# A change to a kernel

A Trainium2 kernel in Tile for eight cores. Each change is traced through the code before it is run; then its result is given, and at the end why.

## The inputs

From the reference program:

~~~python
kernel_name = 'mk_xattn_ffn_d2_seqx_r8_4420fe'
~~~

The reference program's inputs, by name, type and shape, before any split over the cores:

~~~text
x: bfloat16 [2, 256, 512]
ctx_4096: bfloat16 [2, 512, 512]
L0_xattn_x1_scale: bfloat16 [1]
L0_xattn_x1_zp: bfloat16 [1]
L0_xattn_x2_scale: bfloat16 [1]
L0_xattn_x2_zp: bfloat16 [1]
L0_ffn_c1_w: bfloat16 [16, 512]
L0_ffn_c2_w: bfloat16 [1792, 16]
L0_ffn_w1: bfloat16 [1792, 512]
L0_ffn_w2t: bfloat16 [1792, 512]
L1_xattn_Wq: bfloat16 [512, 4096]
L1_xattn_bq: bfloat16 [4096]
L1_xattn_Wkv: bfloat16 [512, 2048]
L1_xattn_bkv: bfloat16 [2048]
L1_xattn_Wo: bfloat16 [4096, 512]
L1_xattn_bo: bfloat16 [512]
L1_ffn_route_w: bfloat16 [8, 512]
L1_ffn_A: bfloat16 [8, 16, 512]
L1_ffn_Bw: bfloat16 [8, 512, 16]
~~~

## The kernel

This version passes the check below.

~~~python
import numpy as np
import concourse.bass as bass
from concourse import mybir
from concourse.masks import make_identity
F32 = mybir.dt.float32
F16 = mybir.dt.float16
BF16 = mybir.dt.bfloat16
ALU = mybir.AluOpType
ACTF = mybir.ActivationFunctionType
AX = mybir.AxisListType
MAGIC = 12582912.0
EPS = 1e-5
RSQ = ACTF.Abs_reciprocal_sqrt
GROUPS = [list(range(8))]
def input_shard_spec():
    eight = ("core_a", "core_b", "hbm")
    return {
        "x": ("core_a", ("core_b", "hbm"), None),
        "L1_xattn_Wq": (None, eight),
        "L1_xattn_bq": (eight,),
    }
def kernel(tc, ins, outs):
    nc = tc.nc
    out = outs[0]
    with (
        tc.sbuf_pool(name="w", bufs=1) as wp,
        tc.sbuf_pool(name="a", bufs=1) as ap_,
        tc.sbuf_pool(name="r", bufs=3) as rp,
        tc.psum_pool(name="ps", bufs=1) as pp,
    ):
        with tc.manual_schedule():
            last = body(tc, nc, ins, wp, ap_, rp, pp)
        full = out[:, :, :].rearrange("b s n -> (b s) n").rearrange("(r p) n -> p r n", p=64)
        for i, eng in enumerate((nc.sync, nc.scalar)):
            eng.dma_start(out=full[:, :, i * 256 : (i + 1) * 256], in_=last[i][:])
def body(tc, nc, ins, wp, ap_, rp, pp):
    def mm_bank(shape=(128, 512), dt=F32, name="mm"):
        return pp.tile(list(shape), dt, name=name, tag="mm", bufs=4)
    def pt_bank(shape, dt, name="pt"):
        return pp.tile(list(shape), dt, name=name, tag="pt", bufs=2)
    def o_bank(shape, dt=F32, name="o"):
        return pp.tile(list(shape), dt, name=name, tag="o", bufs=1)
    def sb(shape, dt, name):
        return ap_.tile(list(shape), dt, name=name)
    x = ins["x"]
    ctx = ins["ctx_4096"]
    sc = sb([128, 4], BF16, "sc")
    xn = sb([64, 512], BF16, "xn")
    nc.sync.dma_start(out=xn[:], in_=x[0])
    def load_scalar(eng, i, nme):
        eng.dma_start(
            out=sc[:, i : i + 1],
            in_=ins["L0_xattn_" + nme][:].rearrange("(o f) -> o f", o=1).to_broadcast([128, 1]),
        )
    load_scalar(nc.scalar, 0, "x1_scale")
    load_scalar(nc.scalar, 2, "x2_scale")
    load_scalar(nc.gpsimd, 1, "x1_zp")
    load_scalar(nc.gpsimd, 3, "x2_zp")
    c1d = sb([32, 512], BF16, "c1d")
    nc.vector.memset(c1d[:], 0.0)
    nc.scalar.dma_start(out=c1d[0:16], in_=ins["L0_ffn_c1_w"][:, :])
    wz = sb([128, 512], F16, "wz")
    nc.vector.memset(wz[:], 0.0)
    dum = o_bank([128, 512], F32, "dum")
    def keep_warm(n):
        for _ in range(n):
            nc.tensor.matmul(dum[:], lhsT=wz[:, 0:128], rhs=wz[:], start=True, stop=True)
    TA, TB = (0, 3), (3, 7)
    w2src = ins["L0_ffn_w2t"][:, :].rearrange("(h t p) n -> p h t n", p=128, h=2)
    w2 = {}
    for pc, (t0, t1) in enumerate((TA, TB)):
        for h in range(2):
            w2[pc, h] = wp.tile([128, t1 - t0, 512], BF16, name=f"w2_{pc}{h}")
    def load_w2(pc, h):
        t0, t1 = (TA, TB)[pc]
        nc.sync.dma_start(out=w2[pc, h][:], in_=w2src[:, h, t0:t1, :])
    load_w2(0, 0)
    pid = nc.sync.partition_id()
    bsel = pid // 4
    ctxn = sb([128, 4, 512], BF16, "ctxn")
    ctxT = [wp.tile([128, 4, 512], BF16, name=f"ctxT{i}") for i in range(2)]
    nc.sync.dma_start(out=ctxn[:], in_=ctx[bass.ds(bsel, 1)].rearrange("b (k p) n -> p (b k) n", p=128))
    c2n = sb([128, 14, 16], BF16, "c2n")
    nc.sync.dma_start(out=c2n[:], in_=ins["L0_ffn_c2_w"][:, :].rearrange("(p t) r -> p t r", t=14))
    w1T = wp.tile([128, 4, 1792], BF16, name="w1T")
    nc.sync.dma_start_transpose(out=w1T[:], in_=ins["L0_ffn_w1"][:, :])
    for pc, h in ((1, 0), (1, 1), (0, 1)):
        load_w2(pc, h)
    wk = wp.tile([128, 4, 128], BF16, name="wk")
    wv = wp.tile([128, 4, 128], BF16, name="wv")
    wkv = ins["L1_xattn_Wkv"][:, :].rearrange("(k p) n -> p k n", p=128)
    nc.sync.dma_start(out=wk[:], in_=wkv[:, :, bass.ds(pid * 128, 128)])
    ctxo = sb([128, 4, 512], BF16, "ctxo")
    nc.sync.dma_start(out=ctxo[:], in_=ctx[bass.ds(1 - bsel, 1)].rearrange("b (k p) n -> p (b k) n", p=128))
    nc.sync.dma_start(out=wv[:], in_=wkv[:, :, bass.ds(pid * 128 + 1024, 128)])
    bkv = ins["L1_xattn_bkv"]
    bk = sb([128, 1], BF16, "bk")
    bv = sb([128, 1], BF16, "bv")
    bq = sb([128, 4], BF16, "bq")
    bo = sb([128, 4], BF16, "bo")
    wq = [wp.tile([128, 4, 256], BF16, name=f"wq{i}") for i in range(2)]
    wqsrc = ins["L1_xattn_Wq"][:, :].rearrange("(k p) n -> p k n", p=128)
    with nc.allow_non_contiguous_dma(reason="small bias columns"):
        nc.sync.dma_start(out=bk[:], in_=bkv[bass.ds(pid * 128, 128)].rearrange("(p o) -> p o", o=1))
        nc.sync.dma_start(out=bv[:], in_=bkv[bass.ds(pid * 128 + 1024, 128)].rearrange("(p o) -> p o", o=1))
        nc.sync.dma_start(out=bq[:], in_=ins["L1_xattn_bq"][:].rearrange("(h p) -> p h", p=128))
    nc.sync.dma_start(out=wq[0][:], in_=wqsrc[:, :, 0:256])
    apid = nc.scalar.partition_id()
    absel = apid // 4
    vpid = nc.vector.partition_id()
    vbsel = vpid // 4
    ones16 = sb([128, 128], F16, "ones16")
    nc.vector.memset(ones16[:], 1.0 / 512.0)
    mhalf = sb([64, 1], F32, "mhalf")
    nc.vector.memset(mhalf[:], -0.5)
    epst = sb([128, 1], F32, "epst")
    nc.vector.memset(epst[:], EPS)
    warm = sb([128, 1], F32, "warm")
    nc.scalar.activation(warm[:], epst[:], RSQ)
    id16 = sb([128, 128], F16, "id16")
    make_identity(nc, id16[:])
    idb = sb([128, 128], BF16, "idb")
    make_identity(nc, idb[:])
    st = sb([64, 6], F32, "st")
    nc.vector.bn_stats(st[:], xn[:])
    mv = sb([64, 2], F32, "mv")
    nc.vector.bn_aggr(mv[:], st[:])
    rs1 = sb([64, 1], F32, "rs1")
    nc.vector.tensor_scalar(mv[:, 1:2], mv[:, 1:2], EPS, None, ALU.add)
    nc.gpsimd.tensor_tensor(rs1[:], mv[:, 1:2], mhalf[:], ALU.pow)
    c2d = sb([128, 14, 64], BF16, "c2d")
    nc.gpsimd.memset(c2d[:], 0.0)
    nc.gpsimd.tensor_copy(c2d[:, :, 0:16], c2n[:])
    nc.gpsimd.tensor_copy(c2d[:, :, 32:48], c2n[:])
    scf = sb([128, 2], F32, "scf")
    nc.vector.tensor_copy(scf[:], sc[:, 0:2])
    s1, z1 = scf[:, 0:1], scf[:, 1:2]
    is1 = sb([128, 1], F32, "is1")
    nc.vector.reciprocal(is1[:], s1)
    u1 = sb([64, 512], F32, "u1")
    nc.vector.tensor_scalar(u1[:], xn[:], mv[:, 0:1], rs1[:], ALU.subtract, ALU.mult)
    scf2 = sb([128, 2], F32, "scf2")
    nc.vector.tensor_copy(scf2[:], sc[:, 2:4])
    s2, z2 = scf2[:, 0:1], scf2[:, 1:2]
    is2 = sb([128, 1], F32, "is2")
    nc.vector.reciprocal(is2[:], s2)
    nz2 = sb([128, 128], F16, "nz2")
    nc.vector.tensor_scalar(nz2[:], ones16[:], z2, -512.0, ALU.mult, ALU.mult)
    s12 = sb([128, 1], F32, "s12")
    nc.vector.tensor_mul(s12[:], s1, s2)
    nc.vector.tensor_scalar(u1[:], u1[:], is1[0:64], z1[0:64], ALU.mult, ALU.add)
    nc.vector.tensor_scalar(u1[:], u1[:], MAGIC, MAGIC, ALU.add, ALU.max)
    q1n = sb([64, 512], F16, "q1n")
    nc.vector.tensor_scalar(q1n[:], u1[:], MAGIC + 255.0, MAGIC, ALU.min, ALU.subtract)
    keep_warm(3)
    xps = pt_bank([128, 4, 64], BF16, "xps")
    for k in range(4):
        nc.tensor.transpose(xps[:, k, :], xn[:, k * 128 : (k + 1) * 128], idb[0:64, 0:64])
    xT = sb([128, 4, 64], BF16, "xT")
    nc.scalar.copy(xT[:], xps[:])
    keep_warm(6)
    c1j = sb([32, 512], F32, "c1j")
    c1m = sb([32, 1], F32, "c1m")
    nc.scalar.activation(c1j[:], c1d[:], ACTF.Identity, scale=-1.0 / 512.0, accum_out=c1m[:])
    c1hl = sb([32, 2, 512], F16, "c1hl")
    u2 = [sb([128, 512], F32, f"u2_{k}") for k in range(4)]
    q2 = [sb([128, 512], F16, f"q2_{k}") for k in range(4)]
    nc.scalar.activation(c1j[:], c1d[:], ACTF.Identity, bias=c1m[:])
    nc.gpsimd.tensor_copy(c1hl[:, 0], c1j[:])
    nc.gpsimd.tensor_sub(c1hl[:, 1], c1j[:], c1hl[:, 0])
    for k in range(3):
        nc.scalar.activation(u2[k][:], ctxn[:, k], ACTF.Relu, bias=z2, scale=is2[:])
    nc.vector.tensor_scalar(u2[3][:], ctxn[:, 3], is2[:], z2, ALU.mult, ALU.add)
    q1ps = pt_bank([128, 4, 64], F16, "q1ps")
    for k in range(4):
        nc.tensor.transpose(q1ps[:, k, :], q1n[:, k * 128 : (k + 1) * 128], id16[0:64, 0:64])
    q1T = sb([128, 4, 64], F16, "q1T")
    nc.vector.tensor_scalar(q1T[:], q1ps[:], z1, None, ALU.subtract)
    c2T = sb([64, 1792], BF16, "c2T")
    c2v = c2T[:].rearrange("r (p t) -> r t p", t=14)
    c2ps = []
    for h in range(2):
        ps = mm_bank([64, 7, 128], BF16, "c2ps")
        for t in range(7):
            nc.tensor.transpose(ps[:, t, :], c2d[:, 7 * h + t, :], idb[:])
        c2ps.append(ps)
    def ctx_transposes(kk, src):
        cps = pt_bank([128, 2, 512], BF16, "cps")
        for k in range(2):
            for c in range(4):
                nc.tensor.transpose(
                    cps[:, k, c * 128 : (c + 1) * 128],
                    src[:, c, (2 * kk + k) * 128 : (2 * kk + k + 1) * 128], idb[:],
                )
        return cps
    x1ps = mm_bank([128, 4, 64], F32, "x1ps")
    for n in range(4):
        for k in range(4):
            nc.tensor.matmul(
                x1ps[:, n, :], lhsT=nz2[:], rhs=q1T[:, k, :], start=(n == 0 and k == 0), stop=False,
                skip_group_check=True,
            )
    c1T = sb([128, 2, 4, 64], F16, "c1T")
    nmag = sb([128, 1], F32, "nmag")
    nc.gpsimd.memset(nmag[:], -MAGIC)
    def round_in(k):
        if k == 3:
            nc.vector.tensor_scalar(u2[k][:], u2[k][:], 0.0, 255.0, ALU.max, ALU.min)
        else:
            nc.vector.tensor_scalar(u2[k][:], u2[k][:], 255.0, MAGIC, ALU.min, ALU.add)
    def round_out(k):
        if k == 1:
            nc.scalar.activation(q2[k][:], u2[k][:], ACTF.Identity, bias=nmag[:])
        elif k == 3:
            nc.vector.tensor_scalar(q2[k][:], u2[k][:], MAGIC, MAGIC, ALU.add, ALU.subtract)
        else:
            nc.vector.tensor_scalar(q2[k][:], u2[k][:], MAGIC, None, ALU.subtract)
    round_in(0)
    round_in(3)
    round_in(1)
    round_out(0)
    round_out(1)
    round_in(2)
    round_out(3)
    round_out(2)
    c1ps = mm_bank([128, 2, 4, 32], F16, "c1ps")
    for k in (0, 1, 3, 2):
        if k == 1:
            for j in range(2):
                for kk in range(4):
                    nc.tensor.transpose(c1ps[:, j, kk, :], c1hl[:, j, kk * 128 : (kk + 1) * 128], id16[0:32, 0:32])
        for n in range(4):
            nc.tensor.matmul(
                x1ps[:, n, :], lhsT=q2[k][:, n * 128 : (n + 1) * 128], rhs=q1T[:, k, :],
                start=False, stop=(k == 2), skip_group_check=True,
            )
    cps = [ctx_transposes(0, ctxn)]
    keep_warm(1)
    nc.scalar.copy(
        c1T[:].rearrange("p j k (d s) -> p (j k) d s", d=2),
        c1ps[:].rearrange("p j k s -> p (j k) s").unsqueeze(2).to_broadcast([128, 8, 2, 32]),
    )
    for h in range(2):
        nc.scalar.copy(c2v[:, 7 * h : 7 * h + 7, :], c2ps[h][:])
    nc.scalar.copy(ctxT[0][:, 0:2, :], cps[0][:])
    x1T = sb([128, 4, 64], F32, "x1T")
    nc.vector.scalar_tensor_tensor(x1T[:], x1ps[:], s12[:], xT[:], ALU.mult, ALU.add)
    xall = sb([128, 8, 4, 64], F16, "xall")
    rec = [wp.tile([128, 8, 64], F16, name=f"rec{h}") for h in range(4)]
    oall = [wp.tile([64, 8, 256], BF16, name=f"oall{i}") for i in range(2)]
    shared = [xall[:], *[r[:] for r in rec], *[o[:] for o in oall]]
    x1h = sb([128, 4, 64], F16, "x1h")
    nc.vector.tensor_copy(x1h[:], x1T[:])
    x1l = sb([128, 4, 64], F16, "x1l")
    nc.vector.tensor_sub(x1l[:], x1T[:], x1h[:])
    rps = o_bank([64, 64], F32, "rps")
    mps = pp.tile([128, 64], F32, name="mps", tag="acc", bufs=1)
    for j, xx, first, last in ((0, x1h, True, False), (1, x1h, False, False), (None, x1h, True, False), (0, x1l, False, True), (None, x1l, False, True)):
        for k in range(4):
            dst, w = (mps, ones16[:]) if j is None else (rps, c1T[:, j, k, :])
            nc.tensor.matmul(dst[:], lhsT=w, rhs=xx[:, k, :], start=(first and k == 0), stop=(last and k == 3))
    cps.append(ctx_transposes(1, ctxn))
    R = sb([64, 64], F16, "R")
    nc.vector.tensor_copy(R[:], rps[:])
    nc.vector.tensor_sub(R[32:64], rps[32:64], R[32:64])
    x1c = sb([128, 4, 64], F16, "x1c")
    nc.vector.tensor_tensor(x1c[:], x1T[:], mps[:].unsqueeze(1).to_broadcast([128, 4, 64]), ALU.subtract)
    sq1 = sb([128, 4, 64], BF16, "sq1")
    nc.scalar.activation(sq1[:], x1c[:], ACTF.Square)
    nc.scalar.copy(ctxT[0][:, 2:4, :], cps[1][:])
    inter = []
    for pc, (t0, t1) in enumerate((TA, TB)):
        it = mm_bank([128, (t1 - t0) * 128], F32, f"inter{pc}")
        for h in range(2):
            nc.tensor.matmul(
                it[h * 64 : (h + 1) * 64, :], lhsT=R[:],
                rhs=c2T[:, h * 896 + t0 * 128 : h * 896 + t1 * 128], start=True, stop=True,
            )
        inter.append(it)
    masks, bmax = [], []
    for pc, it in enumerate(inter):
        nb = it.shape[1] // 32
        bm = sb([128, nb], F32, f"bmax{pc}")
        nc.vector.tensor_reduce(bm[:], it[:].rearrange("p (b s) -> p b s", s=32), AX.X, ALU.max)
        bmax.append(bm)
    for pc, it in enumerate(inter):
        nb = it.shape[1] // 32
        mask = sb([128, nb, 32], F16, f"mask{pc}")
        nc.vector.tensor_tensor(
            mask[:], it[:].rearrange("p (b s) -> p b s", s=32), bmax[pc][:].unsqueeze(2).to_broadcast([128, nb, 32]),
            ALU.is_equal,
        )
        masks.append(mask)
    mTs = {}
    def mask_transposes(pc):
        t0, t1 = (TA, TB)[pc]
        mflat = masks[pc][:].rearrange("p b s -> p (b s)")
        mT = pt_bank([128, t1 - t0, 128], F16, "mT")
        for t in range(t1 - t0):
            nc.tensor.transpose(mT[:, t, :], mflat[:, t * 128 : (t + 1) * 128], id16[:])
        mTs[pc] = mT
    hp = [mm_bank([128, 7, 64], F32, "hps") for h in range(2)]
    def h_tiles(h, t0, t1):
        for t in range(t0, t1):
            for k in range(4):
                c = (7 * h + t) * 128
                nc.tensor.matmul(
                    hp[h][:, t, :], lhsT=w1T[:, k, c : c + 128], rhs=x1c[:, k, :],
                    start=(k == 0), stop=(k == 3),
                )
    h_tiles(0, 0, 4)
    vps = o_bank([128, 64], F32, "vps")
    for k in range(4):
        nc.tensor.matmul(vps[:], lhsT=ones16[:], rhs=sq1[:, k, :], start=(k == 0), stop=(k == 3))
    rs2 = sb([128, 64], F32, "rs2")
    nc.scalar.activation(rs2[:], vps[:], RSQ, bias=epst[:])
    h_tiles(0, 4, 7)
    h_tiles(1, 0, 4)
    mask_transposes(0)
    h_tiles(1, 4, 7)
    mask_transposes(1)
    G, Hs = {}, {}
    for h in range(2):
        Hs[h] = sb([128, 7, 64], F16, f"Hs{h}")
        rsb = rs2[:].unsqueeze(1).to_broadcast([128, 7, 64])
        nc.vector.scalar_tensor_tensor(Hs[h][:], hp[h][:], 0.0, rsb, ALU.max, ALU.mult)
        for pc in (h, 1 - h):
            t0, t1 = (TA, TB)[pc]
            g = sb([128, t1 - t0, 64], F16, f"G{pc}{h}")
            nc.vector.tensor_tensor(g[:], mTs[pc][:, :, h * 64 : (h + 1) * 64], Hs[h][:, t0:t1, :], ALU.mult)
            G[pc, h] = g
    fps = mm_bank([128, 4, 64], F32, "fps")
    for i, (pc, h) in enumerate(((0, 0), (1, 0), (1, 1), (0, 1))):
        nt = G[pc, h].shape[1]
        for t in range(nt):
            for n in range(4):
                nc.tensor.matmul(
                    fps[:, n, :], lhsT=w2[pc, h][:, t, n * 128 : (n + 1) * 128], rhs=G[pc, h][:, t, :],
                    start=(i == 0 and t == 0 and n == 0), stop=(i == 3 and t == nt - 1), skip_group_check=True,
                )
    with tc.collective(replica_groups=GROUPS, shared_outs=shared, sems=7) as cc:
        SCALE = 1.0 / float(np.sqrt(128.0))
        KT = wp.tile([128, 2, 512], F16, name="KT")
        V = wp.tile([128, 2, 4, 128], F16, name="V")
        bqs = sb([128, 4], F32, "bqs")
        def k_proj(i):
            kps = mm_bank(name="kps")
            for k in range(4):
                nc.tensor.matmul(kps[:], lhsT=wk[:, k, :], rhs=ctxT[i][:, k, :], start=(k == 0), stop=(k == 3))
            return kps
        def k_out(kps, bb):
            nc.scalar.activation(
                KT[:, bass.ds(bb, 1), :].rearrange("p b s -> p (b s)"), kps[:], ACTF.Identity, bias=bk[:]
            )
        def v_proj(i, vp=None, s0=0, s1=4):
            vp = vp or mm_bank([128, 4, 128], name="vp")
            for s in range(s0, s1):
                for k in range(4):
                    nc.tensor.matmul(
                        vp[:, s, :], lhsT=ctxT[i][:, k, s * 128 : (s + 1) * 128], rhs=wv[:, k, :],
                        start=(k == 0), stop=(k == 3),
                    )
            return vp
        def v_out(vp, bb):
            nc.vector.tensor_copy(
                V[:, bass.ds(bb, 1), :, :].rearrange("p b s d -> p (b s d)"), vp[:].rearrange("p s d -> p (s d)")
            )
        kps0 = k_proj(0)
        x2h = sb([128, 4, 64], F16, "x2h")
        nc.vector.tensor_add(x2h[:], fps[:], x1T[:])
        x2q = sb([128, 4, 64], BF16, "x2q")
        nc.scalar.activation(x2q[:], x2h[:], ACTF.Square)
        m3 = pp.tile([128, 64], F32, name="m3", tag="acc", bufs=1)[:]
        v3 = o_bank([128, 64], F32, "v3")[:]
        for k in range(4):
            nc.tensor.matmul(m3, lhsT=ones16[:], rhs=x2h[:, k, :], start=(k == 0), stop=(k == 3))
        for k in range(4):
            nc.tensor.matmul(v3, lhsT=ones16[:], rhs=x2q[:, k, :], start=(k == 0), stop=(k == 3))
        msq = sb([128, 64], F32, "msq")
        nc.scalar.activation(msq[:], m3, ACTF.Square)
        var3 = sb([128, 64], F32, "var3")
        nc.vector.tensor_sub(var3[:], v3, msq[:])
        x2c = sb([128, 4, 64], F32, "x2c")
        nc.vector.tensor_tensor(x2c[:], x2h[:], m3.unsqueeze(1).to_broadcast([128, 4, 64]), ALU.subtract)
        rs3 = sb([128, 64], F32, "rs3")
        nc.scalar.activation(rs3[:], var3[:], RSQ, bias=epst[:])
        xn3 = sb([128, 4, 64], F16, "xn3")
        nc.vector.tensor_tensor(xn3[:], x2c[:], rs3[:].unsqueeze(1).to_broadcast([128, 4, 64]), ALU.mult)
        inc = cc.remote_dma_broadcast_einops(xall[:], xn3[:], remote_sem=cc.sems[0], repeat="R p k t -> S p R k t")
        cc.wait_inc(cc.sems[0], inc, acquire=[xall[:]])
        cpo = [ctx_transposes(i, ctxo) for i in range(2)]
        nc.scalar.copy(ctxT[1][:, 0:2, :], cpo[0][:])
        nc.vector.tensor_copy(ctxT[1][:, 2:4, :], cpo[1][:])
        x2T = sb([128, 4, 64], F32, "x2T")
        nc.vector.tensor_add(x2T[:], fps[:], x1T[:])
        vp0 = v_proj(0)
        nc.scalar.activation(warm[:], rs3[:, 0:1], ACTF.Exp)
        wosrc = ins["L1_xattn_Wo"][:, :].rearrange("(r g p) n -> g p r n", p=128, g=4)
        wo = [wp.tile([128, 8, 512], BF16, name=f"wo{h}") for h in range(4)]
        an = sb([128, 512], BF16, "an")
        rn = sb([8, 512], BF16, "rn")
        bwn = sb([128, 8, 64], BF16, "bwn")
        nc.gpsimd.memset(wq[1][0:1, 0, 0:1], 0.0)
        nc.sync.dma_start(out=wq[1][:], in_=wqsrc[:, :, 256:512])
        nc.sync.dma_start(out=an[:], in_=ins["L1_ffn_A"][:, :, :].rearrange("e r d -> (e r) d"))
        nc.sync.dma_start(out=rn[:], in_=ins["L1_ffn_route_w"][:, :])
        nc.sync.dma_start(out=wo[0][:], in_=wosrc[0])
        nc.sync.dma_start(out=wo[1][:], in_=wosrc[1])
        nc.sync.dma_start(
            out=bwn[:], in_=ins["L1_ffn_Bw"][:, :, :].rearrange("e (p t) r -> p e (t r)", t=4)
        )
        with nc.allow_non_contiguous_dma(reason="small bias columns"):
            nc.sync.dma_start(out=bo[:], in_=ins["L1_xattn_bo"][:].rearrange("(h p) -> p h", p=128))
        nc.sync.dma_start(out=wo[2][:], in_=wosrc[2])
        nc.sync.dma_start(out=wo[3][:], in_=wosrc[3])
        k_out(kps0, absel)
        nc.vector.tensor_scalar(bqs[:], bq[:], SCALE, None, ALU.mult)
        v_out(vp0, vbsel)
        kps1 = k_proj(1)
        k_out(kps1, 1 - absel)
        means = {}
        accs = []
        mone = sb([128, 1], F32, "mone")
        nc.vector.memset(mone[:], -1.0)
        incs, QT, OT, units, pairs = {}, {}, {}, {}, {}
        def q_proj(h, k0=0, k1=4):
            if h == 0:
                for b in range(2):
                    QT[h, b] = mm_bank([128, 256], name="qps")
                    for k in range(4):
                        nc.tensor.matmul(
                            QT[h, b][:], lhsT=wq[0][:, k, 0:128], rhs=xall[:, 4 * b : 4 * b + 4, k, :],
                            start=(k == 0), stop=(k == 3),
                        )
                return
            if k0 == 0:
                QT[h] = mm_bank([128, 8, 64], name="qps")
            qps = QT[h]
            for k in range(k0, k1):
                nc.tensor.matmul(
                    qps[:], lhsT=wq[h // 2][:, k, (h % 2) * 128 : (h % 2 + 1) * 128], rhs=xall[:, :, k, :],
                    start=(k == 0), stop=(k == 3),
                )
        def q_out(h):
            if h == 0:
                for b in range(2):
                    qb = rp.tile([128, 256], F16, name=f"QTs{b}", bufs=1)
                    if b == 0:
                        nc.vector.tensor_scalar(qb[:], QT[h, b][:], bq[:, h : h + 1], SCALE, ALU.add, ALU.mult)
                    else:
                        nc.scalar.activation(qb[:], QT[h, b][:], ACTF.Identity, bias=bqs[:, h : h + 1], scale=SCALE)
                    QT[h, b] = qb[:]
                return
            q = rp.tile([128, 512], F16, name="QT", bufs=2)
            src = QT[h][:].rearrange("p r t -> p (r t)")
            nc.scalar.activation(q[:], src, ACTF.Identity, bias=bqs[:, h : h + 1], scale=SCALE)
            for b in range(2):
                QT[h, b] = q[:, b * 256 : (b + 1) * 256]
        def where(u):
            return u // 4, (u // 2) % 2, u % 2
        def stage_s(u):
            h, b, qt = where(u)
            sps = mm_bank(name="sps")
            nc.tensor.matmul(sps[:], lhsT=QT[h, b][:, qt * 128 : (qt + 1) * 128], rhs=KT[:, b, :], start=True, stop=True)
            units[u] = sps
        def stage_m(u):
            sps = units[u]
            nm = rp.tile([128, 1], F32, name="nm", bufs=4)
            nc.vector.tensor_reduce(nm[:], sps[:], AX.X, ALU.max, negate=True)
            units[u] = (sps, nm)
        def stage_e(u):
            sps, nm = units[u]
            P = rp.tile([128, 512], F16, name="P", bufs=4)
            sm = rp.tile([128, 1], F32, name="sm", bufs=4)
            nc.scalar.activation(P[:], sps[:], ACTF.Exp, bias=nm[:], accum_out=sm[:])
            units[u] = (P, sm)
        def stage_r(u):
            P, sm = units[u]
            rs = rp.tile([128, 1], F32, name="rs", bufs=4)
            if u in POOL_R:
                nc.gpsimd.tensor_tensor(rs[:], sm[:], mone[:], ALU.pow)
            else:
                nc.vector.reciprocal(rs[:], sm[:])
            units[u] = (P, rs)
        def stage_n(u):
            P, rs = units[u]
            Pn = rp.tile([128, 512], F16, name="Pn", bufs=3)
            if u in POOL_N:
                nc.gpsimd.tensor_tensor(Pn[:], P[:], rs[:].to_broadcast([128, 512]), ALU.mult)
            else:
                nc.vector.tensor_scalar(Pn[:], P[:], rs[:], None, ALU.mult)
            units[u] = Pn
        POOL_N = (9, 11, 13)
        POOL_R = POOL_N
        whole = {}
        def stage_t(u):
            h, b, qt = where(u)
            if qt == 0:
                ptp = pt_bank([128, 4, 256], F16, "ptp")
                pairs[h, b] = [ptp[:, m, :] for m in range(4)]
                whole[h, b] = ptp
            Pn = units[u]
            for m in range(4):
                nc.tensor.transpose(pairs[h, b][m][:, qt * 128 : (qt + 1) * 128], Pn[:, m * 128 : (m + 1) * 128], id16[:])
        def stage_c(h, b):
            pts = rp.tile([128, 4, 256], F16, name="pts", bufs=2)
            eng = nc.scalar.copy if b == 1 and h < 3 else nc.vector.tensor_copy
            eng(pts[:], whole[h, b][:])
            pairs[h, b] = [pts[:, m, :] for m in range(4)]
        def stage_o(h, b):
            pts = pairs[h, b]
            ops_ = o_bank([128, 256], name="ops")
            for m in range(4):
                nc.tensor.matmul(ops_[:], lhsT=V[:, b, m, :], rhs=pts[m], start=(m == 0), stop=(m == 3))
            pairs[h, b] = ops_
        def stage_w(h, b):
            ops_ = pairs[h, b]
            if b == 0:
                OT[h] = rp.tile([128, 8, 64], F16, name="OT", bufs=4)
            dst, src = OT[h][:, b * 4 : (b + 1) * 4, :], ops_[:].rearrange("p (r t) -> p r t", t=64)
            if b == 1:
                nc.scalar.activation(dst, src, ACTF.Identity, bias=bv[:])
            else:
                nc.vector.tensor_scalar(dst, src, bv[:], None, ALU.add)
            if b == 1:
                incs[h] = cc.remote_dma_broadcast_einops(
                    rec[h][:], OT[h][:], remote_sem=cc.sems[1 + h], rearrange="R p S t -> S p R t"
                )
        def wo_piece(h, r0, r1):
            if not accs:
                accs.append(pp.tile([128, 4, 64], F32, name="acc", tag="acc", bufs=1))
            acc = accs[0]
            if r0 == 0:
                cc.wait_inc(cc.sems[1 + h], incs[h], acquire=[rec[h][:]])
            for r in range(r0, r1):
                for n in range(4):
                    nc.tensor.matmul(
                        acc[:, n, :], lhsT=wo[h][:, r, n * 128 : (n + 1) * 128], rhs=rec[h][:, r, :],
                        start=(h == 0 and r == 0 and n == 0), stop=(h == 3 and r == 7), skip_group_check=True,
                    )
        art = sb([128, 4, 137], F16, "art")
        ac = sb([128, 512], F16, "ac")
        rc = sb([8, 512], F16, "rc")
        bwc = sb([128, 4, 128], BF16, "bwc")
        bwT = sb([128, 128, 4], BF16, "bwT")
        x2b = sb([128, 4, 64], F32, "x2b")
        def side_work(_):
            f = sb([8, 256], F32, "rf")
            nc.gpsimd.tensor_add(f[:], rn[:, 0:256], rn[:, 256:512])
            w = 128
            while w:
                nc.gpsimd.tensor_add(f[:, 0:w], f[:, 0:w], f[:, w : 2 * w])
                w //= 2
            m = sb([8, 1], F32, "rm")
            nc.gpsimd.tensor_scalar(m[:], f[:, 0:1], -1.0 / 512.0, None, ALU.mult)
            nc.gpsimd.tensor_tensor(ac[:], an[:], am[:].to_broadcast([128, 512]), ALU.add)
            nc.gpsimd.tensor_tensor(rc[:], rn[:], m[:].to_broadcast([8, 512]), ALU.add)
            nc.gpsimd.memset(art[:, :, 136:137], 1.0 / 512.0)
            nc.gpsimd.tensor_copy(
                bwc[:].rearrange("p t (e r) -> p t e r", r=16), bwn[:].rearrange("p e (t r) -> p t e r", r=16)
            )
            nc.gpsimd.tensor_tensor(x2b[:], x2T[:], bo[:].unsqueeze(2).to_broadcast([128, 4, 64]), ALU.add)
        def ffn_transposes(i):
            if i == 0:
                aps = mm_bank([128, 4, 136], F16, "aps")
                for k in range(4):
                    nc.tensor.transpose(aps[:, k, 0:128], ac[:, k * 128 : (k + 1) * 128], id16[:])
                    nc.tensor.transpose(aps[:, k, 128:136], rc[:, k * 128 : (k + 1) * 128], id16[0:8, 0:8])
                return aps
            bps = mm_bank([128, 4, 128], BF16, "bps")
            for t in range(4):
                nc.tensor.transpose(bps[:, t, :], bwc[:, t, :], idb[:])
            return bps
        vp1 = pp.tile([128, 4, 128], F32, name="vp1", tag="acc", bufs=1)
        q_proj(0)
        q_out(0)
        am = sb([128, 1], F32, "am")
        anj = sb([128, 512], BF16, "anj")
        nc.scalar.activation(anj[:], an[:], ACTF.Identity, scale=-1.0 / 512.0, accum_out=am[:])
        stage_s(0)
        stage_s(1)
        stage_s(2)
        q_proj(1)
        side_work(0)
        stage_m(0)
        stage_m(1)
        stage_e(0)
        stage_r(0)
        stage_n(0)
        stage_e(1)
        stage_m(2)
        v_proj(1, vp1, 0, 1)
        stage_t(0)
        stage_r(1)
        stage_n(1)
        stage_s(3)
        v_proj(1, vp1, 1, 2)
        q_out(1)
        stage_e(2)
        stage_m(3)
        stage_t(1)
        stage_s(4)
        v_proj(1, vp1, 2, 3)
        fw = []
        for u in range(14):
            h, b, qt = where(u)
            if u > 1:
                stage_t(u)
            if 0 < u < 12:
                stage_s(u + 4)
            if u > 0:
                stage_e(u + 2)
                if u + 1 not in POOL_R:
                    stage_r(u + 1)
                if u + 3 < 16:
                    stage_m(u + 3)
                if u + 1 not in POOL_N:
                    stage_n(u + 1)
                if u + 2 in POOL_R:
                    stage_r(u + 2)
                    stage_n(u + 2)
            if u == 1:
                v_proj(1, vp1, 3, 4)
                nc.scalar.copy(
                    V[:, bass.ds(1 - absel, 1), :, :].rearrange("p b s d -> p (b s d)"),
                    vp1[:].rearrange("p s d -> p (s d)"),
                )
            if u == 13:
                stage_r(15)
                stage_n(15)
            if qt == 1:
                stage_c(h, b)
                if u > 1:
                    ph, pb, _ = where(u - 2)
                    stage_w(ph, pb)
            if qt == 0 and u > 0:
                ph, pb, _ = where(u - 1)
                stage_o(ph, pb)
            if 0 < u < 8 and u % 4 < 3:
                q_proj(u // 4 + 2, (0, 2, 3)[u % 4] if u > 3 else (0, 0, 2)[u % 4], (2, 3, 4)[u % 4] if u > 3 else (0, 2, 4)[u % 4])
            if u in (2, 6):
                q_out(u // 4 + 2)
            if u >= 9:
                lo = (u - 9) * 2
                wo_piece(lo // 8, lo % 8, lo % 8 + 2)
            if u in (7, 9):
                fw.append(ffn_transposes(u // 9))
            if u == 8:
                nc.scalar.copy(art[:, :, 0:136], fw[0][:])
            if u == 10:
                nc.scalar.copy(bwT[:].rearrange("p o t -> p t o"), fw[1][:])
        OT3 = rp.tile([128, 8, 64], F16, name="OT", bufs=4)
        tails, pls, opl = [], [], []
        for qt, parts in ((0, ((0, 4),)), (1, ((0, 2), (2, 4)))):
            for m0, m1 in parts:
                ptl = mm_bank([128, m1 - m0, 128], F16, "ptl")
                for m in range(m0, m1):
                    nc.tensor.transpose(ptl[:, m - m0, :], units[14 + qt][:, m * 128 : (m + 1) * 128], id16[:])
                pl = rp.tile([128, m1 - m0, 128], F16, name=f"pl{qt}{m0}", bufs=1)
                (nc.vector.tensor_copy if m0 == 0 and qt else nc.scalar.copy)(pl[:], ptl[:])
                pls += [pl[:, m, :] for m in range(m1 - m0)]
        stage_o(3, 0)
        for qt in range(2):
            ops_ = pt_bank([128, 128], F32, name="opl")
            for m in range(4):
                nc.tensor.matmul(ops_[:], lhsT=V[:, 1, m, :], rhs=pls[4 * qt + m], start=(m == 0), stop=(m == 3))
            opl.append(ops_)
        nc.vector.tensor_scalar(
            OT3[:, 0:4, :], pairs[3, 0][:].rearrange("p (r t) -> p r t", t=64), bv[:], None, ALU.add
        )
        for qt in range(2):
            nc.scalar.activation(
                OT3[:, 4 + 2 * qt : 6 + 2 * qt, :], opl[qt][:].rearrange("p (r t) -> p r t", t=64), ACTF.Identity, bias=bv[:]
            )
        incs[3] = cc.remote_dma_broadcast_einops(
            rec[3][:], OT3[:], remote_sem=cc.sems[4], rearrange="R p S t -> S p R t"
        )
        wo_piece(1, 2, 8)
        wo_piece(2, 0, 8)
        wo_piece(3, 0, 8)
        x3h = sb([128, 4, 64], F16, "x3h")
        nc.vector.tensor_add(x3h[:], accs[0][:], x2b[:])
        x3q = sb([128, 4, 64], BF16, "x3q")
        nc.scalar.activation(x3q[:], x3h[:], ACTF.Square)
        rps4 = mm_bank([64, 9], F32, "rps4")
        for k in range(4):
            nc.tensor.matmul(rps4[:], lhsT=x3h[:, k, :], rhs=art[:, k, 128:137], start=(k == 0), stop=(k == 3))
        hps4 = mm_bank([128, 64], F32, "hps4")
        for k in range(4):
            nc.tensor.matmul(hps4[:], lhsT=art[:, k, 0:128], rhs=x3h[:, k, :], start=(k == 0), stop=(k == 3))
        v4 = o_bank([64, 1], F32, "v4")
        for k in range(4):
            nc.tensor.matmul(v4[:], lhsT=x3q[:, k, :], rhs=ones16[:, 0:1], start=(k == 0), stop=(k == 3))
        x3ps = mm_bank([64, 512], F32, "x3ps")
        for k in range(4):
            nc.tensor.matmul(
                x3ps[:, k * 128 : (k + 1) * 128], lhsT=x3h[:, k, :], rhs=id16[:], start=True, stop=True
            )
        mx = sb([64, 1], F32, "mx")
        nc.vector.tensor_reduce(mx[:], rps4[:, 0:8], AX.X, ALU.max)
        hot = sb([64, 8, 16], F16, "hot")
        nc.vector.tensor_scalar(
            hot[:], rps4[:, 0:8].unsqueeze(2).to_broadcast([64, 8, 16]), mx[:], None, ALU.is_equal
        )
        hT = sb([128, 64], F32, "hT")
        nc.scalar.copy(hT[:], hps4[:])
        mq = sb([64, 1], F32, "mq")
        nc.scalar.activation(mq[:], rps4[:, 8:9], ACTF.Square)
        x3n = sb([64, 512], F32, "x3n")
        nc.scalar.copy(x3n[:], x3ps[:])
        whps = pt_bank([128, 64], F16, "whps")
        nc.tensor.transpose(whps[:], hot[:].rearrange("p e r -> p (e r)"), id16[0:64, 0:64])
        whT = sb([128, 64], F16, "whT")
        nc.vector.tensor_tensor(whT[:], whps[:], hT[:], ALU.mult)
        iv4 = sb([64, 1], F32, "iv4")
        nc.vector.scalar_tensor_tensor(iv4[:], v4[:], EPS, mq[:], ALU.add, ALU.subtract)
        nc.vector.reciprocal(iv4[:], iv4[:])
        nc.vector.tensor_mul(iv4[:], iv4[:], mx[:])
        bwf = bwT[:].rearrange("p o t -> p (o t)")
        fin = [mm_bank([64, 256], F32, f"fin{i}") for i in range(2)]
        for i in range(2):
            nc.tensor.matmul(fin[i][:], lhsT=whT[:], rhs=bwf[:, i * 256 : (i + 1) * 256], start=True, stop=True)
        for i in range(2):
            of = sb([64, 256], BF16, f"of{i}")
            nc.vector.scalar_tensor_tensor(
                of[:], fin[i][:], iv4[:], x3n[:, i * 256 : (i + 1) * 256], ALU.mult, ALU.add
            )
            inc = cc.remote_dma_broadcast_einops(
                oall[i][:], of[:], remote_sem=cc.sems[5 + i], repeat="R p f -> S p R f"
            )
            cc.wait_inc(cc.sems[5 + i], inc, acquire=[oall[i][:]])
    return oall
~~~

## The check

Each version is built for the chip and then run in the instruction-level simulator with its race detector on. The run must end, and the outputs must be finite and agree with the reference within bounds. A version can fail by a data race, a semaphore race, a deadlock, NaN or inf, wrong values, a read of memory that it has not written, or a refusal by the build. The simulator fills memory that was never written with NaN and refuses most reads of bytes that still belong to an earlier tile. Tile gives a tile its slot at its first write; tiles of one tag take their slots in the order in which the code first writes them, while other ready work may be reordered; a deadlock over slots is found when the kernel is built. The race detector takes semaphore waits and drains, with what follows from them, as order. Queue order serves between TensorE's matmuls and transposes, except in the row-tile case below; on another engine it does not order a compute instruction's write after an earlier compute instruction's read, whatever the distance. It also counts as data races, when nothing orders them, two engines on one PSUM bank and 32-partition quadrant, reads included; two matmuls from different row tiles of one tiling mode into one bank and quadrant; and two Pool instructions in which different Q7 cores both read or both write the same 16 partitions, the cores being counted from each operand's start partition. A wait on an engine's compute instruction covers its earlier compute instructions. Most reads of SBUF or PSUM bytes last written under another tensor's name are refused, padding included.

## Change 1, to the kernel above

~~~diff
--- before.py
+++ after.py
@@ -267,7 +267,6 @@
     nc.vector.tensor_tensor(x1c[:], x1T[:], mps[:].unsqueeze(1).to_broadcast([128, 4, 64]), ALU.subtract)
     sq1 = sb([128, 4, 64], BF16, "sq1")
     nc.scalar.activation(sq1[:], x1c[:], ACTF.Square)
-    nc.scalar.copy(ctxT[0][:, 2:4, :], cps[1][:])
     inter = []
     for pc, (t0, t1) in enumerate((TA, TB)):
         it = mm_bank([128, (t1 - t0) * 128], F32, f"inter{pc}")
@@ -313,7 +312,6 @@
     for k in range(4):
         nc.tensor.matmul(vps[:], lhsT=ones16[:], rhs=sq1[:, k, :], start=(k == 0), stop=(k == 3))
     rs2 = sb([128, 64], F32, "rs2")
-    nc.scalar.activation(rs2[:], vps[:], RSQ, bias=epst[:])
     h_tiles(0, 4, 7)
     h_tiles(1, 0, 4)
     mask_transposes(0)
@@ -322,8 +320,9 @@
     G, Hs = {}, {}
     for h in range(2):
         Hs[h] = sb([128, 7, 64], F16, f"Hs{h}")
-        rsb = rs2[:].unsqueeze(1).to_broadcast([128, 7, 64])
-        nc.vector.scalar_tensor_tensor(Hs[h][:], hp[h][:], 0.0, rsb, ALU.max, ALU.mult)
+        nc.scalar.activation(Hs[h][:], hp[h][:], ACTF.Relu)
+        if h == 0:
+            nc.scalar.activation(rs2[:], vps[:], RSQ, bias=epst[:])
         for pc in (h, 1 - h):
             t0, t1 = (TA, TB)[pc]
             g = sb([128, t1 - t0, 64], F16, f"G{pc}{h}")
@@ -343,9 +342,9 @@
         KT = wp.tile([128, 2, 512], F16, name="KT")
         V = wp.tile([128, 2, 4, 128], F16, name="V")
         bqs = sb([128, 4], F32, "bqs")
-        def k_proj(i):
-            kps = mm_bank(name="kps")
-            for k in range(4):
+        def k_proj(i, kps=None, k0=0, k1=4):
+            kps = kps or mm_bank(name="kps")
+            for k in range(k0, k1):
                 nc.tensor.matmul(kps[:], lhsT=wk[:, k, :], rhs=ctxT[i][:, k, :], start=(k == 0), stop=(k == 3))
             return kps
         def k_out(kps, bb):
@@ -365,17 +364,21 @@
             nc.vector.tensor_copy(
                 V[:, bass.ds(bb, 1), :, :].rearrange("p b s d -> p (b s d)"), vp[:].rearrange("p s d -> p (s d)")
             )
-        kps0 = k_proj(0)
+        kps0 = k_proj(0, None, 0, 2)
         x2h = sb([128, 4, 64], F16, "x2h")
-        nc.vector.tensor_add(x2h[:], fps[:], x1T[:])
+        f0 = sb([128, 4, 64], F32, "f0")
+        nc.vector.tensor_tensor(f0[:], fps[:], rs2[:].unsqueeze(1).to_broadcast([128, 4, 64]), ALU.mult)
+        nc.vector.tensor_add(x2h[:], f0[:], x1T[:])
         x2q = sb([128, 4, 64], BF16, "x2q")
         nc.scalar.activation(x2q[:], x2h[:], ACTF.Square)
         m3 = pp.tile([128, 64], F32, name="m3", tag="acc", bufs=1)[:]
         v3 = o_bank([128, 64], F32, "v3")[:]
         for k in range(4):
             nc.tensor.matmul(m3, lhsT=ones16[:], rhs=x2h[:, k, :], start=(k == 0), stop=(k == 3))
+        k_proj(0, kps0, 2, 3)
         for k in range(4):
             nc.tensor.matmul(v3, lhsT=ones16[:], rhs=x2q[:, k, :], start=(k == 0), stop=(k == 3))
+        k_proj(0, kps0, 3, 4)
         msq = sb([128, 64], F32, "msq")
         nc.scalar.activation(msq[:], m3, ACTF.Square)
         var3 = sb([128, 64], F32, "var3")
@@ -392,7 +395,7 @@
         nc.scalar.copy(ctxT[1][:, 0:2, :], cpo[0][:])
         nc.vector.tensor_copy(ctxT[1][:, 2:4, :], cpo[1][:])
         x2T = sb([128, 4, 64], F32, "x2T")
-        nc.vector.tensor_add(x2T[:], fps[:], x1T[:])
+        nc.gpsimd.tensor_add(x2T[:], f0[:], x1T[:])
         vp0 = v_proj(0)
         nc.scalar.activation(warm[:], rs3[:, 0:1], ACTF.Exp)
         wosrc = ins["L1_xattn_Wo"][:, :].rearrange("(r g p) n -> g p r n", p=128, g=4)
@@ -490,7 +493,7 @@
             else:
                 nc.vector.tensor_scalar(Pn[:], P[:], rs[:], None, ALU.mult)
             units[u] = Pn
-        POOL_N = (9, 11, 13)
+        POOL_N = (7, 9, 11, 13)
         POOL_R = POOL_N
         whole = {}
         def stage_t(u):
@@ -504,7 +507,7 @@
                 nc.tensor.transpose(pairs[h, b][m][:, qt * 128 : (qt + 1) * 128], Pn[:, m * 128 : (m + 1) * 128], id16[:])
         def stage_c(h, b):
             pts = rp.tile([128, 4, 256], F16, name="pts", bufs=2)
-            eng = nc.scalar.copy if b == 1 and h < 3 else nc.vector.tensor_copy
+            eng = nc.scalar.copy if b == 1 and h < 2 else nc.vector.tensor_copy
             eng(pts[:], whole[h, b][:])
             pairs[h, b] = [pts[:, m, :] for m in range(4)]
         def stage_o(h, b):
@@ -560,17 +563,23 @@
                 bwc[:].rearrange("p t (e r) -> p t e r", r=16), bwn[:].rearrange("p e (t r) -> p t e r", r=16)
             )
             nc.gpsimd.tensor_tensor(x2b[:], x2T[:], bo[:].unsqueeze(2).to_broadcast([128, 4, 64]), ALU.add)
-        def ffn_transposes(i):
-            if i == 0:
-                aps = mm_bank([128, 4, 136], F16, "aps")
-                for k in range(4):
-                    nc.tensor.transpose(aps[:, k, 0:128], ac[:, k * 128 : (k + 1) * 128], id16[:])
-                    nc.tensor.transpose(aps[:, k, 128:136], rc[:, k * 128 : (k + 1) * 128], id16[0:8, 0:8])
-                return aps
-            bps = mm_bank([128, 4, 128], BF16, "bps")
-            for t in range(4):
-                nc.tensor.transpose(bps[:, t, :], bwc[:, t, :], idb[:])
-            return bps
+        ft = {}
+        def ffn_transposes(u):
+            if u in (3, 4, 5, 6):
+                if u == 3:
+                    ft[0] = pp.tile([128, 4, 136], F16, name="aps", tag="acc", bufs=1)
+                aps, k = ft[0], u - 3
+                nc.tensor.transpose(aps[:, k, 0:128], ac[:, k * 128 : (k + 1) * 128], id16[:])
+                nc.tensor.transpose(aps[:, k, 128:136], rc[:, k * 128 : (k + 1) * 128], id16[0:8, 0:8])
+            if u == 7:
+                nc.scalar.copy(art[:, :, 0:136], ft[0][:])
+            if u in (8, 9):
+                if u == 8:
+                    ft[1] = pp.tile([128, 4, 128], BF16, name="bps", tag="acc", bufs=1)
+                for t in range(2 * (u - 8), 2 * (u - 7)):
+                    nc.tensor.transpose(ft[1][:, t, :], bwc[:, t, :], idb[:])
+            if u == 9:
+                nc.scalar.copy(bwT[:].rearrange("p o t -> p t o"), ft[1][:])
         vp1 = pp.tile([128, 4, 128], F32, name="vp1", tag="acc", bufs=1)
         q_proj(0)
         q_out(0)
@@ -601,7 +610,6 @@
         stage_t(1)
         stage_s(4)
         v_proj(1, vp1, 2, 3)
-        fw = []
         for u in range(14):
             h, b, qt = where(u)
             if u > 1:
@@ -640,15 +648,10 @@
                 q_proj(u // 4 + 2, (0, 2, 3)[u % 4] if u > 3 else (0, 0, 2)[u % 4], (2, 3, 4)[u % 4] if u > 3 else (0, 2, 4)[u % 4])
             if u in (2, 6):
                 q_out(u // 4 + 2)
-            if u >= 9:
-                lo = (u - 9) * 2
-                wo_piece(lo // 8, lo % 8, lo % 8 + 2)
-            if u in (7, 9):
-                fw.append(ffn_transposes(u // 9))
-            if u == 8:
-                nc.scalar.copy(art[:, :, 0:136], fw[0][:])
-            if u == 10:
-                nc.scalar.copy(bwT[:].rearrange("p o t -> p t o"), fw[1][:])
+            ffn_transposes(u)
+            if u >= 10:
+                for hr in range(3 * (u - 10), 3 * (u - 9)):
+                    wo_piece(hr // 8, hr % 8, hr % 8 + 1)
         OT3 = rp.tile([128, 8, 64], F16, name="OT", bufs=4)
         tails, pls, opl = [], [], []
         for qt, parts in ((0, ((0, 4),)), (1, ((0, 2), (2, 4)))):
@@ -675,7 +678,7 @@
         incs[3] = cc.remote_dma_broadcast_einops(
             rec[3][:], OT3[:], remote_sem=cc.sems[4], rearrange="R p S t -> S p R t"
         )
-        wo_piece(1, 2, 8)
+        wo_piece(1, 4, 8)
         wo_piece(2, 0, 8)
         wo_piece(3, 0, 8)
         x3h = sb([128, 4, 64], F16, "x3h")
~~~

### Trace

1. The hunks, in the diff's order.
   - At sq1: `nc.scalar.copy(ctxT[0][:, 2:4, :], cps[1][:])` goes (pt-tag PSUM to SBUF).
   - At vps: the `rs2` activation goes from its old place.
   - In the G loop: `Hs[h]` becomes a ScalarE Relu of `hp[h]`, and `rs2` is written after Hs0.
   - `k_proj` gains `kps, k0, k1`.
   - `kps0` is split 0..2, 2..3, 3..4, and new `f0` (SBUF, F32, 1024 B) holds fps times rs2.
   - `x2T` is computed on GpSimd from f0 and x1T.
   - `POOL_N` gains 7.
   - `stage_c` with h = 2, b = 1 moves to VectorE.
   - `ffn_transposes` is sliced over u = 3..9, and its PSUM moves from tag mm to tag acc.
   - The loop tail calls it, and `wo_piece` runs three r values a trip from u = 10.
   - After the loop, the remainder is `wo_piece(1, 4, 8)`.

2. Scale removed from Hs. Does the result still carry rs2? Before, Hs was max(hp, 0) times rs2, with rs2 indexed by token. Now Hs is Relu(hp), G is mask times Hs, and fps sums over hidden rows for each token. The ones matmul into vps gives every partition the same token value, so `nc.vector.tensor_tensor(f0[:], fps[:], rs2[:].unsqueeze(1)...` multiplies each token column by its factor after the sum. The algebra agrees. The VectorE instruction takes one PSUM tensor, fps, as the PSUM page allows.

3. Moved rs2. Can its later place block TensorE? vps holds tag o until the activation reads it. The next o tile is v3, written after fps. The ScalarE queue has Relu(hp0), then rs2, then Relu(hp1). hp0 needs h_tiles(0, 4, 7), which does not wait on rs2. hp1 needs h_tiles(1, ...), which also needs no rs2. No cycle arises.

4. x2T on GpSimd. Its operands are `f0` and `x1T`, both SBUF, so the ban on GpSimd touching PSUM is respected. VectorE writes f0 before x2h, and x2b on Pool reads x2T over the same 128 partitions, each core reading its own 16. fps now has f0 as its last reader, so its mm slot frees earlier.

5. The acc tag has one slot. First writes run mps, m3, vp1, aps, bps, acc. vp1's last read is the ScalarE copy at u = 1. aps is first written at u = 3 and read into art at u = 7. bps is written at u = 8 and 9 and read into bwT at u = 9. acc is first written at u = 10. Each reader is issued before the next tile's writer, so no slot waits on later work. aps takes 4 * 136 * 2 = 1088 B and fits a bank. ac and rc come from side_work, issued before the loop, so the transposes only wait.

6. wo_piece indices. At u = 10, hr is 0, 1, 2. At u = 12, it is 6, 7, 8, so (1, 0, 1) runs the second `wait_inc`. At u = 13, it is 9, 10, 11, so h = 1 has r up to 3. The remainder starts at 4, and none is skipped or repeated. incs[0] is set by stage_w(0, 1) at u = 5 and incs[1] at u = 9, both before use. Each wait is made once.

7. POOL_N with 7. At u = 5 the body runs stage_e(7), then stage_r(6), stage_n(6), and, as u + 2 = 7, stage_r(7) and stage_n(7). At u = 6 both are skipped for 7. Pn has three slots, so unit 7 takes unit 4's slot, whose transposes ran at u = 4. stage_t(7) follows at u = 7. GpSimd tensor_tensor on SBUF P and rs is the form already used for 9. The VectorE `stage_c` for h = 2 reads PSUM and writes SBUF, which is legal.

8. Split k_proj. Do interleaved groups disturb kps0? kps0 is in an mm bank, m3 in the acc bank and v3 in the o bank. By the PSUM page of the Trainium skill, the clearing done by a group's first matmul is confined to its own bank and quadrants, so kps0's partial sum survives. Flags are start at k = 0 and stop at k = 3, across the three calls. `kps or mm_bank` keeps the passed tile.

9. The operand of that split: who writes ctxT[0] for k = 2 and 3? In the old code two copies filled it: `nc.scalar.copy(ctxT[0][:, 0:2, :], cps[0][:])` and the one with `2:4`. The first stays. The second is removed in the first hunk. The added lines, searched in turn, write Hs, rs2, kps0, f0, x2h, x2T, aps, art, bps, bwT and, through `wo_piece`, acc. None writes `ctxT[0]`. The unchanged copies with `ctxT[1]` fill the other tile. No DMA targets ctxT[0] either.

10. Could something else cover those bytes? `cps.append(ctx_transposes(1, ctxn))` still fills the PSUM tile, but nothing reads it afterwards; its slot simply frees for a mask tile. ctxT[0] is a distinct wp tile of [128, 4, 512] BF16 with its own name in a bufs=1 pool, 4096 B per partition, of which 2048 B are written. The other 2048 B never are.

11. The first reader is `k_proj(0, kps0, 2, 3)`, whose `rhs=ctxT[i][:, k, :]` with k = 2 covers the first unwritten KiB. `k_proj(0, kps0, 3, 4)` covers the second, and `v_proj(0)` reads the same slices as lhsT. This holds on every schedule, on every core, with no race involved. If the read were let through, NaN would flow through kps0 into KT, then into every score.

12. Weighing: the forecast is a failure at the k = 2 matmul of the split K projection, an access to never-written bytes of ctxT[0]. The same cause could be reported as NaN, but the read comes first. The moved scale, the acc tag, the wait counts and the Pool unit show no fault that would come earlier.

Verdict before the run: it reads memory that it has not written, or goes out of bounds (chance of passing: 3 in 100).

### Result

The version read memory that it had not written, or went out of bounds.

~~~text
concourse.bass_interp.WorkerFailure: Worker process crashed during simulation: 1 (exit code 1), 2 (exit code 1), 3 (exit code 1), 4 (exit code 1), 5 (exit code 1), 6 (exit code 1), 7 (exit code 1), 8 (exit code 1)
Worker 1 raised RuntimeError: Attempt to read data for sbuf tensor ctxT0_129 (id: 15) accessed memory that's uninitialized
(The other workers' errors are in this exception's `raised`, and on stderr.)
~~~

## Trying a fix

Steps 9 to 11 found it: the message's `ctxT0_129` is `ctxT[0]`, whose k = 2 and 3 slices lost their only copy. Restored before `mask_transposes(1)`, the copy fills them and frees the pt slot of `cps[1]` in time. Workers 1 to 8 all crashed.

~~~diff
--- before.py
+++ after.py
@@ -268,4 +268,5 @@
     sq1 = sb([128, 4, 64], BF16, "sq1")
     nc.scalar.activation(sq1[:], x1c[:], ACTF.Square)
+    nc.scalar.copy(ctxT[0][:, 2:4, :], cps[1][:])
     inter = []
     for pc, (t0, t1) in enumerate((TA, TB)):
~~~

Both halves of `ctxT[0]` are now written before the K and V projections. The copy stands where the passing kernel had it, so the two pt slots turn over as before, with no new tile. What remains untested is whatever the first fault hid: the three acc-tag tiles, the unscaled F16 `Hs`, Pool unit 7 and the `wo_piece` counts. Recounting them shows no fault, so a pass is likely. Chance of passing: 87 in 100.

The patched version passed the check.

The run confirms the cure in the simulator; the patched version was not run on a chip. It takes back one deletion and keeps every other hunk, though no run tested those hunks singly. By the code, the copy could also stand after `rs2 = sb([128, 64], F32, "rs2")`, still ahead of `mask_transposes(1)`; that place was not run. The forecast's "three acc-tag tiles" is false: the tag has six, `mps`, `m3`, `vp1`, `aps`, `bps` and `acc`.

## Why change 1 failed

The rule is the check's: for most reads, a matmul's among them, a byte must be written before it is read, and transposes into PSUM write no SBUF operand. Before the change, the deleted `2:4` copy carried the second PSUM tile over ahead of both projections. A chip would be harmed as well (not run): the code gives those columns no value, so on each core K and V for one batch would be formed in part from whatever SBUF held.

The trace in hindsight. Step 9 decided it, and it holds: its search for a remaining writer of the k = 2 and 3 slices came up empty. The reader that step 12 forecasts, the k = 2 matmul, is likely, but the message names only the tensor.

Step 6 is right in its counts. The `cc.wait_inc` that it names holds no engine: it only declares that the semaphore will gain the count, and the later reads of `rec[h]` wait for it. Step 11 is false in its last clause, "then into every score": `k_out(kps0, absel)` fills only one batch of `KT`, and the other batch comes from `kps1` and `ctxT[1]`, so on each core NaN would reach the scores of one batch alone. This does not touch the verdict.

The patched version keeps the acc tag moves, `POOL_N` with 7, the Pool `x2T` and the moved `rs2`, and together they pass in the simulator.

To carry over. When a change deletes a write such as a copy, list every later read of the bytes it filled and find the remaining writer of each; transposes left in PSUM do not fill the SBUF operand.
